# A change to a kernel

A Trainium2 kernel in raw Bass. Each change is traced through the code before it is run; then its result is given, and at the end why.

## The inputs

From the reference program:

~~~python
kernel_name = 'mk_decoder_preln_d1_seqx_r4_b5a06d'
~~~

The reference program's inputs, by name, type and shape:

~~~text
x: float32 [8, 256, 512]
ctx_1024: float32 [8, 256, 256]
fside_BxSx2_0: float32 [8, 256, 2]
L0_attn_wqkv: float32 [1536, 512]
L0_attn_wg: float32 [512, 512]
L0_attn_wo: float32 [512, 512]
L0_attn_gn_weight: float32 [8]
L0_attn_gn_bias: float32 [8]
L0_xattn_Wq: float32 [512, 512]
L0_xattn_Wkv: float32 [256, 1024]
L0_xattn_Wout: float32 [512, 512]
L0_xattn_bout: float32 [512]
L0_ffn_gate_w: float32 [8, 512]
L0_ffn_expert_fc1: float32 [8, 352, 512]
L0_ffn_expert_fc2: float32 [8, 352, 512]
L0_ffn_expert_proj: float32 [8, 512, 352]
L0_ffn_shared_fc1: float32 [1408, 512]
L0_ffn_shared_fc2: float32 [1408, 512]
L0_ffn_shared_proj: float32 [512, 1408]
L0_ffn_shared_gate_w: float32 [1, 512]
~~~

## The kernel

This version passes the check below. Parts that the changes do not touch are left out, as marked.

~~~python
from contextlib import ExitStack
import concourse.bass as bass
import numpy as np
from concourse import mybir
FP32 = mybir.dt.float32
FP32R = mybir.dt.float32r
FP16 = mybir.dt.float16
BF16 = mybir.dt.bfloat16
I32 = mybir.dt.int32
ALU = mybir.AluOpType
ACT = mybir.ActivationFunctionType
AX = mybir.AxisListType
P = 128
B, S, C = 8, 256, 512
NT = B * S // P
# ... lines 16 to 18 left out
RH, RD, ROT = 8, 64, 32
XH, XD, CTXW = 32, 16, 256
CKT = CTXW // P
E, FE, FS = 8, 352, 1408
SLOTS = (2 * NT * P + E - 1 + E * (P - 1)) // P
def as_f32(ap):
    return ap.bitcast(FP32)
def matmul3(nc, out, left, right, start, stop):
    (lh, ll), (rh, rl) = left, right
    nc.tensor.matmul(out, ll, rh, start=start, stop=False)
    nc.tensor.matmul(out, lh, rl, start=False, stop=False)
    return nc.tensor.matmul(out, lh, rh, start=False, stop=stop)
# ... lines 31 to 37 left out
class First:
    def __init__(self, nc):
        def sb(stack, name, shape, dt=FP32):
            return stack.enter_context(nc.sbuf_tensor("a_first_" + name, shape, dt))
        with ExitStack() as view:
            self.xh, self.xl = (sb(view, k, [P, KT, S], FP32R) for k in ("xh", "xl"))
            self.ch, self.cl = (sb(view, k, [P, CKT, S], FP32R) for k in ("ch", "cl"))
            self.craw = sb(view, "craw", [P, CKT, S])
            ac, hi, bs = sb(view, "ac", [P, 2, 2, S]), sb(view, "hi", [P, 2, 2, S], FP32R), sb(view, "bs", [P, 2, 2, S])
        with ExitStack() as view:
            sb(view, "under_lo", [P, 2 * KT * S + 3 * CKT * S + 2 * 4 * S])
# ... lines 49 to 62 stand in the diff
    held = []
    with ExitStack() as mem:
        def sb(name, shape, dt=FP32):
            return mem.enter_context(nc.sbuf_tensor("a_" + name, shape, dt))
        def sem(name):
            held.append(nc.alloc_semaphore("a_" + name))
            return held[-1]
        raw = table
        with nc.sbuf_tensor("a_q_hi", [P, 2, 2, S], FP32R) as q_hi:
            pass
        qT, kT = sb("qT", [P, KT, S]), sb("kT", [P, KT, S])
        wh, wl = [slots[k] for k in (0, 3, 6, 8, 2)], [slots[k] for k in (1, 4, 7, 9, 5)]
        qwh, kvh, qwl, kvl = (slots[k] for k in (0, 1, 3, 4))
# ... lines 76 to 80 left out
        first.xn = xn
# ... lines 82 to 87 left out
        with nc.sbuf_tensor("a_csr", [P, 2, NT, P], FP32) as csr:
# ... lines 89 to 92 left out
        with ExitStack() as view:
            view.enter_context(nc.sbuf_tensor("a_q_under_lo", [P, 4, 2, S], FP32))
# ... lines 95 to 112 left out
        def pb(name, shape):
            return mem.enter_context(nc.psum_tensor("a_" + name, shape, FP32))
        tp = pb("tp", [P, KT, S])
        gemm = pb("gemm", [P, 2, C])
        sc = pb("sc", [P, 2, 512])
        rt = pb("rt", [P, KT, S])
# ... lines 119 to 134 left out
        gemm_done, gemm_act = sem("gemm_done"), sem("gemm_act")
# ... lines 136 to 141 left out
        y_done, z_done, zh_done, zl_done = sem("y_done"), sem("z_done"), sem("zh_done"), sem("zl_done")
# ... lines 143 to 149 left out
        def _(sp):
# ... lines 151 to 174 left out
            for which in range(2):
                for g in range(B):
                    sp.dma_start(pack_dram[g, which, 3 * XD:3 * XD + 2, :, :, :].rearrange("r h c (a s) -> (r h c a) s", a=TB),
                                 fix[:, which, :]).then_inc(fix_out, 16)
# ... lines 179 to 184 left out
            sp.wait_ge(gemm_done, 8 * B)
            sp.dma_start(first.craw[:, :, :], ctx_dram[0, :, :, :]).then_inc(ctx0_in, 16)
            sp.wait_ge(cl0_done, 1)
            sp.dma_start(first.craw[:, :, :], ctx_dram[1, :, :, :]).then_inc(first.ctx_in, 16)
            for n in range(4):
                which, c = n // 2, n % 2
                landed = out0[max(n - 1, 0)]
                for split, done, terms in ((hi0, rh0_done, ((0, 2), (0, 1))[which]), (lo0, rl0_done, ((1,), (2,))[which])):
                    sp.wait_ge(done, n + 1)
                    for x in terms:
                        sp.dma_start(pack_dram[0, which, x * XD:(x + 1) * XD, :, c, :].rearrange("(r i) h s -> (i h) r s", r=2),
                                     as_f32(split[which][:, :, c, :])).then_inc(landed, 16)
                if n == 2:
                    sp.wait_ge(fix_out, 32 * B)
# ... lines 199 to 206 stand in the diff
            def transpose_x(b, first):
                pe.wait_ge(xn_done, b + 1)
                if not first:
                    pe.wait_ge(k_done, b)
                for t in range(TB):
                    for k in range(KT):
                        last = nc.tensor.transpose(tp[:, k, t * P:(t + 1) * P], xn[:, t, k * P:(k + 1) * P], ident[:, :])
                last.then_inc(tx_done, 1)
            def gemm_chunk(b, c, first, ks=range(KT)):
                if 0 in ks and (not first or c >= 2):
                    if first:
# ... lines 218 to 224 left out
                bank = gemm[:, c % 2, :]
# ... lines 226 to 228 left out
                if c >= 6:
# ... lines 230 to 234 left out
                    last.then_inc(gemm_done, 1)
# ... lines 236 to 258 left out
            def ret(b, p):
                pe.wait_ge(sd_done, b * 4 + p + 2)
                if p == 0:
                    pe.wait_ge(y_done, b + 1)
                for j, at, cols in ((0, slice(0, S), slice(0, S)), (1, slice(P, S), slice(S, 384))):
                    for e in range(2):
                        h = 2 * p + e
                        last = nc.tensor.matmul(rt[e * RD:(e + 1) * RD, p, at], vraw[:, j, h * RD:(h + 1) * RD],
                                                sd[:, p % 2, e, cols], start=j == 0, stop=j == 1)
                last.then_inc(ret_done, 1)
            def transpose_q(b):
# ... lines 270 to 272 left out
                for t in range(TB):
                    for k in range(KT):
                        last = nc.tensor.transpose(tp[:, k, t * P:(t + 1) * P], qk[:, 0, t, k * P:(k + 1) * P], ident[:, :])
                last.then_inc(tq_done, 1)
            def transpose_k(b):
                pe.wait_ge(rot_added, b * 4 + 4)
                pe.wait_ge(gemm_act, b * 8 + 4)
                pe.wait_ge(q_done, b + 1)
                for t in range(TB):
# ... lines 282 to 287 stand in the diff
                    pe.wait_ge(zl_done, b * 2 + 2 + half)
                    for t in range(TB):
                        if half == 0:
                            pe.wait_ge(kq_read, 3 + t)
                        for k in range(2 * half, 2 * half + 2):
                            last = matmul3(nc, gemm[:, t, :], (zh[:, k, t * P:(t + 1) * P], zl[:, k, t * P:(t + 1) * P]),
# ... lines 294 to 337 left out
            def body(b, lead):
                if lead:
                    output(b - 1)
                for p in range(KT):
                    if p == 0:
                        pe.wait_ge(xl_done, b + 2)
                    gemm_chunk(b + 1, p, False, (0, 1))
                    if p + 1 < KT:
                        scores(b, p + 1)
                    gemm_chunk(b + 1, p, False, (2, 3))
                    ret(b, p)
                gemm_chunk(b + 1, 4, False)
                transpose_q(b + 1)
                gemm_chunk(b + 1, 5, False, (0, 1))
                pe.wait_ge(gst_done, b + 1)
                nc.tensor.matmul(sc[:, 0, 0:2 * KT], blk[:, :], gm[:, :, :], start=True, stop=True).then_inc(gmm_done, 1)
                gemm_chunk(b + 1, 5, False, (2, 3))
                transpose_k(b + 1)
                gemm_chunk(b + 1, 6, False)
                transpose_x(b + 2, False)
                gemm_chunk(b + 1, 7, False)
                scores(b + 1, 0)
            def last_body(b):
# ... lines 361 to 372 left out
                nc.tensor.matmul(sc[:, 0, 0:2 * KT], blk[:, :], gm[:, :, :], start=True, stop=True).then_inc(gmm_done, 1)
                first_q(0)
                turn_table(4)
                turn_table(5)
# ... lines 377 to 390 stand in the diff
            first_turn(0).then_inc(tile_tx, 1)
            run_in(4)
            pe.wait_ge(xn_done, 1)
            first_turn(1).then_inc(tx_done, 1)
            run_in(12)
            pe.wait_ge(tile_xl, 1)
            for c in range(8):
# ... lines 398 to 400 left out
                if c == 4:
                    transpose_q(0)
                if c == 5:
                    transpose_k(0)
# ... lines 405 to 410 stand in the diff
            with pe.Fori(1, B - 2) as b:
                body(b, True)
            body(B - 2, True)
            last_body(B - 1)
        @block.vector
        def _(dve):
            def tile_at(b, t):
                return X[:, t, :] if isinstance(b, int) and b == B else X[:, b * TB + t, :]
# ... lines 419 to 435 left out
            def x_low(b, high=xh, low=xl):
                dve.wait_ge(xh_done, b + 1)
                nc.vector.tensor_tensor(low[:, :, :], tp[:, :, :], as_f32(high[:, :, :]), ALU.subtract).then_inc(xl_done, 1)
            def first_take(which, n):
                dve.wait_ge(kq_mm, 2 * which + n + 1)
# ... lines 441 to 443 left out
                src = gemm[:, n, :].rearrange("p (r s) -> p r s", s=S)
# ... lines 445 to 448 left out
            def rotate(c, gb, first=False):
# ... lines 450 to 452 left out
                t, which = c % 2, c // 2
                src = gemm[:, c % 2, :].rearrange("p (h d) -> p h d", h=RH)
# ... lines 455 to 528 left out
            def body(b, lead, base):
                own = Chain(dve, dve_own, 0 if isinstance(b, int) else OWN, b, base)
                x_low(b + 1)
                decayed(b, 0)
                cap_gate(b)
                if lead:
                    add_output(b - 1)
                decayed(b, 1)
                numerators(b)
                rotate(0, b + 1)
                decayed(b, 2)
                dve.wait_ge(d_done, b + 1)
                reciprocals((0, 1))
                rotate(1, b + 1)
                if not lead:
                    dve.wait_ge(x_in[2], 16)
                statistics(own, b + 2)
                decayed(b, 3)
                reciprocals((2, 3))
                group_stats(b, 1, 0)
                group_stats(b, 1, 1)
                rotate(2, b + 1)
                reciprocals((4, 5))
                own.step(reciprocals((6, 7)))
                rotate(3, b + 1)
                group_stats(b, 3, 2)
                own.step(group_stats(b, 3, 3))
                group_sums(own)
                gate_products(own)
                variances(own, b)
                coefficients(own, b)
                normalize(b + 2)
                dve.wait_ge(y_done, b + 2)
                dve.wait_ge(mish_done, b + 1)
                nc.vector.tensor_tensor(z[:, :, :], y[:, :, :], mish[:, :, :], ALU.mult)\
                    .then_inc(z_done, 1)
                if isinstance(b, int) and b == B - 2:
                    next_low_half(0)
                    next_low_half(1)
                return base + own.n
# ... lines 569 to 632 left out
            def first_low_x(t, high, done):
                dve.wait_ge(high, 1)
                at = slice(t * P, (t + 1) * P)
# ... lines 636 to 685 left out
        def _(act):
            def chunk_out(c, gb):
                act.wait_ge(gemm_done, gb * 8 + c + 1)
                bank = gemm[:, c % 2, :]
                if c < 4:
                    src = bank.rearrange("p (h d) -> p h d", h=RH)[:, :, ROT:RD]
                    dst = qk[:, c // 2, c % 2, :].rearrange("p (h d) -> p h d", h=RH)[:, :, ROT:RD]
                    nc.scalar.copy(dst, src).then_inc(gemm_act, 1)
                elif c < 6:
                    nc.scalar.copy(vraw[:, c - 4, :], bank).then_inc(gemm_act, 1)
                else:
                    g = 2 * (c - 6)
                    nc.scalar.copy(graw[:, g:g + 2, :].rearrange("p m s -> p (m s)"), bank).then_inc(gemm_act, 1)
            def q_out(b):
                act.wait_ge(tq_done, b + 1)
                nc.scalar.copy(qT[:, :, :], tp[:, :, :]).then_inc(q_done, 1)
            def k_out(b):
                act.wait_ge(tk_done, b + 1)
                nc.scalar.copy(kT[:, :, :], tp[:, :, :]).then_inc(k_done, 1)
            def next_high(n):
                act.wait_ge(next_in[n], 16)
                nc.scalar.copy(slots[1 - n], raw[:, n, :]).then_inc(next_done, 1)
            def normed(b):
                act.wait_ge(coef_done, b + 1)
                for m in range(KT):
                    last = nc.scalar.activation(y[:, m, :], rt[:, m, :], ACT.Identity, bias=gb[:, m:m + 1], scale=ga[:, m:m + 1])
                last.then_inc(y_done, 1)
# ... lines 713 to 721 stand in the diff
                for c in range(5):
                    chunk_out(c, b + 1)
                q_out(b + 1)
                if isinstance(b, int) and b == B - 2:
                    next_high(0)
                chunk_out(5, b + 1)
                k_out(b + 1)
                normed(b)
                if isinstance(b, int) and b == B - 2:
                    next_high(1)
                act.wait_ge(mish_done, b + 1)
                chunk_out(6, b + 1)
                act.wait_ge(z_done, b + 1)
                act.wait_ge(added, b * 2 + 1)
                for m in (slice(0, 2), slice(2, 4)):
                    nc.scalar.copy(zh[:, m, :], z[:, m, :]).then_inc(zh_done, 1)
                chunk_out(7, b + 1)
            def last_body(b):
                act.wait_ge(tx_done, B + 1)
                nc.scalar.copy(first.xh[:, :, :], tp[:, :, :]).then_inc(xh_done, 1)
                act.wait_ge(ctx0_in, 16)
                nc.scalar.copy(first.ch[:, :, :], first.craw[:, :, :]).then_inc(ch0_done, 1)
# ... lines 744 to 751 left out
                def table_out(a, z):
                    for g in range(a, z):
                        act.wait_ge(tab_mm, g + 1)
                        nc.scalar.copy(table[:, :, g * S:(g + 1) * S], tp[:, g % 2 * 2:g % 2 * 2 + 2, :]).then_inc(tab_read, 1)
# ... lines 756 to 763 left out
                for half, m in enumerate((slice(0, 2), slice(2, 4))):
                    act.wait_ge(z_done, b + 1 + half)
                    nc.scalar.copy(zh[:, m, :], z[:, m, :]).then_inc(zh_done, 1)
# ... lines 767 to 769 left out
            def high_piece(n):
                c, cols = part(n)
                act.wait_ge(raw_in[n], 16)
                nc.scalar.copy(wh[c][:, cols], raw[:, c % 2, cols]).then_inc(wh_done, 1)
            def first_high_x(t, turned, done):
                act.wait_ge(turned, 1)
                at = slice(t * P, (t + 1) * P)
                nc.scalar.copy(xh[:, :, at], (tp, rt)[t][:, :, at]).then_inc(done, 1)
# ... lines 778 to 782 left out
            chunk_out(0, 0)
            chunk_out(1, 0)
            high_piece(3)
            chunk_out(2, 0)
            chunk_out(3, 0)
            high_piece(4)
            chunk_out(4, 0)
            q_out(0)
            high_piece(5)
# ... lines 792 to 799 stand in the diff
        @block.gpsimd
        def _(pool):
            def flat(a):
                return a[:, :, :].rearrange("p m s -> p (m s)")
# ... lines 804 to 816 left out
            def first_sum(which, n):
                pool.wait_ge(kq_read, 2 * which + n + 1)
# ... lines 819 to 821 left out
            def first_low(which, n):
                pool.wait_ge(rh0_done, 2 * which + n + 1)
                nc.gpsimd.tensor_tensor(lo0[which][:, :, n, :], ac0[which][:, :, n, :], as_f32(hi0[which][:, :, n, :]), ALU.subtract)\
                    .then_inc(rl0_done, 1)
            def body(b):
                denominators(b)
                pool.wait_ge(tk_done, b + 1)
                rotated(0, b + 1)
                rotated(1, b + 1)
                root(b + 2)
                rotated(2, b + 1)
                rotated(3, b + 1)
                group_root(b)
                for half, m in enumerate((slice(0, 2), slice(2, 4))):
                    pool.wait_ge(zh_done, b * 2 + (1 + half))
                    nc.gpsimd.tensor_tensor(zl[:, m, :], z[:, m, :], as_f32(zh[:, m, :]), ALU.subtract).then_inc(zl_done, 1)
# ... lines 838 to 870 left out
def cross_attention(nc, X, Wa, Wb, first, csT, wb_dram, ctx_dram, bout_dram, pack_dram, ident, held, final, lead, ws_dram, gate_dram, const_dram, tri_dram):
    VW = 32
    HP = XH // 2
    with ExitStack() as mem:
        def sb(name, shape, dt=FP32):
            return mem.enter_context(nc.sbuf_tensor("b_" + name, shape, dt))
        def sem(name):
            return nc.alloc_semaphore("b_" + name)
        wh, wl = Wa[:, 0:3, :], Wa[:, 3:6, :]
        qT, kT = (Wb[:, 2 * n:2 * n + 2, :].rearrange("p a (m s) -> p (a m) s", s=S) for n in range(2))
        xh = sb("xh", [P, KT, S], FP32R)
        xn = sb("xn", [P, TB, C])
        ch, cl = sb("ch", [P, CKT, S], FP32R), sb("cl", [P, CKT, S], FP32R)
# ... lines 884 to 887 left out
        at = sb("at", [P, 2, S])
        attn = sb("attn", [P, TB, C])
        ah, al = xh, xl
        vn = sb("vn", [P, TB, C])
        ac = sb("ac", [P, 2, 2, S])
        with nc.sbuf_tensor("b_bs", [P, 2, 2, S], FP32) as bs:
            pass
        lo = sb("lo", [P, 2, 2, S], FP32R)
        hi = sb("hi", [P, 2, 2, S], FP32R)
# ... lines 897 to 907 left out
        def pb(name, shape):
            return mem.enter_context(nc.psum_tensor("b_" + name, shape, FP32))
        rt = pb("rt", [P, 4, 512])
# ... lines 911 to 913 left out
        raw_in, bout_in, ctx_in = sem("raw_in"), sem("bout_in"), first.ctx_in
# ... lines 915 to 917 left out
        ready, chunk_in = sem("ready"), first.chunk_in
        var_done, rstd_done, xn_done = sem("var_done"), sem("rstd_done"), sem("xn_done")
        ch_done, cl_done, fvar_done, frstd_done = sem("ch_done"), sem("cl_done"), sem("fvar_done"), sem("frstd_done")
        gm_mm, gm_read = [sem("gm_mm0"), sem("gm_mm1")], [sem("gm_read0"), sem("gm_read1")]
# ... lines 922 to 928 left out
        block = mem.enter_context(nc.Block())
# ... lines 930 to 932 left out
                (-10, "q", 0, (0, 1)), (-9, "q", 0, (2,)), (-8, "q", 0, (3,)), (-8, "q", 1, (0,)), (-7, "q", 1, (1,)), (-6, "q", 1, (2, 3)),
                (27, "o", 0, (0,)), (27, "o", 1, (0,)), (-4, "v", 0, (0, 1)), (-3, "v", 1, (0,)), (-2, "v", 1, (1,)),
                (30, "w", 0, (0, 1)), (31, "w", 0, (2, 3))]
        PARTS = {"x": 1, "k": 2, "q": 4, "v": 2, "o": 1, "w": 4}
# ... lines 937 to 942 stand in the diff
        def uses(g, what, n):
            place = [use[1:] for use in ORDER].index((what, n))
            ahead = ORDER[place][0] // T
            total, per = 0, 0
            for m, use in enumerate(ORDER):
                if m % 2 == place % 2:
                    more, done = ahead - use[0] // T + (m <= place), int(use[1] in AHEAD)
                    if isinstance(g, int):
# ... lines 951 to 953 left out
            return total if isinstance(g, int) else g * per + total
# ... lines 955 to 969 left out
        def over(engine):
            for what in ("q", "v"):
                engine.wait_ge(gm_read[BANK[what, 1]], uses(B - 1, what, 1))
        def fresh(g):
            return isinstance(g, int) and g <= 0
# ... lines 975 to 979 left out
        def _(sp):
# ... lines 981 to 983 left out
            def rotated_out(g, n):
                which, c = n // 2, n % 2
                for split, done, out, terms in ((hi, rh_done, hi_out, ((0, 2), (0, 1))[which]), (lo, rl_done, lo_out, ((1,), (2,))[which])):
                    sp.wait_ge(done, g * 4 + (n - 3))
                    sp.sem_inc(ready, 1)
                    for x in terms:
                        sp.dma_start(pack_dram[g, which, x * XD:(x + 1) * XD, :, c, :].rearrange("(r i) h s -> (i h) r s", r=2),
                                     as_f32(split[:, :, c, :])).then_inc(out[c], 16)
            def chunk(g, f):
                c = f // 2
                if f % 2 == 0 and not fresh(g):
                    sp.wait_ge(hi_out[c], g * 64)
                    sp.sem_inc(ready, 1)
                    sp.wait_ge(lo_out[c], g * 32)
                    sp.sem_inc(ready, 1)
                if fresh(g) and f == 3:
                    sp.wait_ge(cl_done, 1)
                if fresh(g) and f == 2:
                    sp.wait_ge(first.last_out, 48)
                    for n in range(2):
                        sp.wait_ge(gm_read[BANK["v", n]], uses(0, "v", n))
                if not fresh(g):
                    sp.wait_ge(st_mm, (g - 1) * HP + (4 * f + 4))
                first.load_chunk(sp, (kT, qT), pack_dram, g, f)
            def maxima(g, k):
                sp.wait_ge(mt_done, g * 4 + (k + 1))
                for c in range(2):
                    for e in range(2):
                        row = 64 * e + 48 + c
                        sp.dma_start(as_f32(qT[row:row + 1, 4 * k:4 * k + 4, :]),
                                     as_f32(mT[8 * c + e:8 * c + e + 7:2, k % 2, :])).then_inc(m_moved[k % 2], 16)
            def lead_loads():
                over(sp)
                sp.dma_start(lead.wraw[0][:, 1, :], ws_dram[0, :, :]).then_inc(lead.raw_in[0], 16)
                sp.dma_start(lead.graw[:, :, :], gate_dram).then_inc(lead.const_in, 16)
                sp.dma_start(lead.const[:, :], const_dram).then_inc(lead.const_in, 16)
                sp.dma_start(lead.tri[:, :], tri_dram).then_inc(lead.const_in, 16)
# ... lines 1021 to 1033 stand in the diff
                    for n, step in enumerate(SUMS):
                        for d in due(i, live, step + 2):
                            if not fresh(b + d):
                                rotated_out(b + d, n)
                    for f in range(4):
                        for d in due(i, live, 4 * f - 4):
# ... lines 1040 to 1045 stand in the diff
        def _(pe):
# ... lines 1047 to 1052 stand in the diff
                    pe.wait_ge(mx_done, p)
                for t in range(TB):
                    for e in range(2):
                        r = slice(64 * e, 64 * e + 3 * XD + 2)
                        last = nc.tensor.matmul(rt[:, row_bank(g, p) + e, t * S:(t + 1) * S], qT[r, p, t * P:(t + 1) * P], kT[r, p, :], start=True, stop=True)
                last.then_inc(row_mm, 1)
            def logits(g, p):
# ... lines 1060 to 1062 left out
                if fresh(g) and p == 0:
                    pe.wait_ge(mx_done, LAGS + 1)
                pe.wait_ge(e_done, g * HP + (p + 1))
                for j in range(TB):
                    for e in range(2):
                        r = slice(64 * e, 64 * e + 3 * XD + 2)
# ... lines 1069 to 1088 left out
            def turn_maxima(g, k):
                pe.wait_ge(nm_done, g * 4 + (k + 1))
                for t in range(TB):
                    last = nc.tensor.transpose(av[:, S + t * P:S + (t + 1) * P], nm[:, t, :], ident[:, :])
                last.then_inc(mt_mm, 1)
            def use(g, what, n, parts):
                bank = BANK[what, n]
# ... lines 1096 to 1143 left out
                if PARTS[what] - 1 in parts:
                    last.then_inc(gm_mm[bank], 1)
            def lead_turn(t):
                pe.wait_ge(lead.xn_done, t + 1)
                if t < 2:
                    for n in range(2):
                        pe.wait_ge(gm_read[BANK["w", n]], uses(B - 2, "w", n))
# ... lines 1151 to 1169 left out
            def lead_up():
                pe.wait_ge(lead.w_done, 1)
                for m in range(KT):
                    o = slice(m * P, (m + 1) * P)
                    matmul3(nc, lead.products[:, 0, :], (lead.w[0][:, 0, o], lead.w[0][:, 1, o]), (lead.xh[0][:, m, :], lead.xl[0][:, m, :]),
                            m == 0, m == KT - 1)
            def body(b, live):
                for i in range(T):
# ... lines 1178 to 1191 stand in the diff
                        lead_turn(i - 4)
                    if isinstance(b, int) and b == B and i == 10:
                        lead_router((0, 1))
                    for d, q in quads(i, live, LAGV):
                        values(b + d, q)
                    for step, what, n, parts in PLAN:
# ... lines 1198 to 1208 stand in the diff
        def _(dve):
            def bn_first(g):
                nc.vector.bn_stats(out=st[:, 0, :], in_=X[:, g * TB, :])
# ... lines 1212 to 1224 left out
            def take(g, what, n):
                bank = BANK[what, n]
                src = gm[:, bank, :]
                a = slice(n % 2 * P, (n % 2 + 1) * P)
                if what in ("x", "o"):
                    high, low, done, ahead = (xh, xl, xh_done, 1) if what == "x" else (ah, al, ah_done, 0)
                    dve.wait_ge(done, g * 2 + (n + 1 - 2 * ahead))
                    nc.vector.tensor_tensor(low[:, :, a], src.rearrange("p (m s) -> p m s", s=P), as_f32(high[:, :, a]), ALU.subtract)\
                        .then_inc(gm_read[bank], 1)
                elif what in ("k", "q"):
                    dve.wait_ge(gm_mm[bank], uses(g, what, n))
# ... lines 1236 to 1240 left out
                    last.then_inc(gm_read[bank], 1)
                elif what == "w":
                    dve.wait_ge(gm_mm[bank], uses(g, what, n))
# ... lines 1244 to 1260 left out
            def group(g, q, own):
                dve.wait_ge(attn_done, g * 8 + (q + 1))
                dve.wait_ge(nat_done, g * 8 + (q + 1))
                src = nat[:, 0:S].rearrange("p (q d) -> p q d", d=VW)
# ... lines 1265 to 1284 left out
            def body(b, live):
                if isinstance(b, int):
                    own = Chain(dve, dve_own, base=counted["n"])
                else:
                    own = Chain(dve, dve_own, PER, b, counted["n"] - 2 * PER)
                for i in range(T):
                    if isinstance(b, int) and b == B:
                        if i == 0:
                            lead_shift()
                        if 6 <= i < 10:
                            lead_low(i - 6)
                        if i == 14:
                            lead_low(4)
                            lead_low(5)
                    for step, what, n in ENDS:
                        for d in due(i, live, step + 1):
                            if not (fresh(b + d) and step < 0):
                                take(b + d, what, n)
                    for d, p in pairs(i, live, 0):
                        maximum(b + d, p)
                    for k in range(4):
                        for d in due(i, live, 4 * k + 3):
                            negate(b + d, k, own)
                    for d, q in quads(i, live, LAGV + 1):
                        group(b + d, q, own)
                    for d in due(i, live, -16):
                        if not fresh(b + d) and not second(b + d):
                            bn_first(b + d)
                    for d in due(i, live, -15):
                        if not fresh(b + d) and not second(b + d):
                            statistics(b + d, own)
                    for t in range(TB):
                        for d in due(i, live, -14 + t):
                            if not fresh(b + d) and not second(b + d):
                                normalize(b + d, t)
                    if not (isinstance(b, int) and b > B):
                        for d in due(i, live, 45):
                            final_first(b + d, own)
                        for d in due(i, live, 46):
                            final_statistics(b + d, own)
                if isinstance(b, int):
                    counted["n"] += own.n
                else:
                    assert own.n == PER, own.n
                    counted["n"] += (B - 3) * PER
# ... lines 1330 to 1334 left out
            def lead_low(t):
                dve.wait_ge(lead.xh_done, t + 1)
                at = slice(t % 4 * P, (t % 4 + 1) * P)
# ... lines 1338 to 1340 left out
            dve.sem_inc(mx_done, 1)
            for done in (var_done, rstd_done, xn_done):
                dve.sem_inc(done, 1)
            bodies(dve, body)
        @block.scalar
        def _(act):
            def take(g, what, n):
                bank = BANK[what, n]
                src = gm[:, bank, :]
                a = slice(n % 2 * P, (n % 2 + 1) * P)
                if what in ("x", "o", "v"):
                    act.wait_ge(gm_mm[bank], uses(g, what, n))
                if what == "x":
                    if n == 0 and not (isinstance(g, int) and g < 3):
                        for t in range(TB):
                            act.wait_ge(gm_mm[BANK["w", t]], uses(g - 3, "w", t))
                    if n == 0 and second(g):
                        act.wait_ge(first.last_out, 48)
                    nc.scalar.copy(xh[:, :, a], src.rearrange("p (m s) -> p m s", s=P)).then_inc(xh_done, 1)
                elif what == "o":
                    if n == 0 and not (isinstance(g, int) and g + 2 >= B):
                        for c in range(2):
                            act.wait_ge(gm_mm[BANK["q", c]], uses(g + 2, "q", c))
                    nc.scalar.copy(ah[:, :, a], src.rearrange("p (m s) -> p m s", s=P)).then_inc(ah_done, 1)
# ... lines 1365 to 1371 stand in the diff
                nc.scalar.copy(ch[:, :, :], landed[:, :, :]).then_inc(ch_done, 1)
            def high_rows(g, n):
                act.wait_ge(summed, g * 4 + (n - 3))
                if not (second(g) and n < 2):
                    act.wait_ge(hi_out[n % 2], g * 64 + (-32 if n >= 2 else -64))
                nc.scalar.copy(hi[:, :, n % 2, :], ac[:, :, n % 2, :]).then_inc(rh_done, 1)
            def maxima_out(g, k):
                act.wait_ge(mt_mm, g * 4 + (k + 1))
                if not (fresh(g) and k < 2):
                    act.wait_ge(m_moved[k % 2], g * 128 + k // 2 * 64)
                nc.scalar.copy(mT[:, k % 2, :], av[0:32, S:2 * S]).then_inc(mt_done, 1)
            def values_out(g, q):
                act.wait_ge(av_done, g * 8 + (q + 3))
                nc.scalar.copy(at[:, q % 2, :], av[:, 0:S]).then_inc(at_done, 1)
            def exponentials(g, p):
# ... lines 1387 to 1390 left out
                nc.scalar.activation(pf[:, s:s + 2, :], rt[:, 2:4, :], ACT.Exp, scale=XD ** -0.5, bias=zero[:, :]).then_inc(e_done, 1)
# ... lines 1392 to 1396 left out
            def lead_high(t):
                act.wait_ge(lead.tx_done, t + 1)
                at = slice(t % 4 * P, (t % 4 + 1) * P)
                turned = (gm[:, t % 2, :] if t < 4 else lead.products[:, 2 + t % 2, :]).rearrange("p (m s) -> p m s", s=P)
                nc.scalar.copy(lead.xh[t // 4][:, :, at], turned).then_inc(lead.xh_done, 1)
            def body(b, live):
                for i in range(T):
                    if isinstance(b, int) and b == 0:
                        if i == 12:
                            act.wait_ge(raw_in, 16)
                            nc.scalar.copy(wh[:, 2, :], raw[:, :]).then_inc(wh_done, 1)
                        if i in (1, 2):
                            take(0, "v", i - 1)
                    if isinstance(b, int) and b == B:
                        if 1 <= i < 5:
                            lead_normal(i - 1)
                        if 5 <= i < 9:
                            lead_high(i - 5)
                        if i == 0:
                            act.wait_ge(lead.const_in, 48)
                            nc.scalar.copy(lead.gwh[:, :, :], lead.graw[:, :, :]).then_inc(lead.gwh_done, 1)
                    for step, what, n in ENDS:
                        for d in due(i, live, step + 1):
                            if not (fresh(b + d) and step < 0):
                                take(b + d, what, n)
                    for d in due(i, live, -16):
                        if not fresh(b + d):
                            high_context(b + d)
                    for d, p in pairs(i, live, LAGS):
                        exponentials(b + d, p)
                    for n, step in enumerate(SUMS):
                        for d in due(i, live, step + 1):
                            if not fresh(b + d):
                                high_rows(b + d, n)
                    for k in range(4):
                        for d in due(i, live, 4 * k + 4):
                            maxima_out(b + d, k)
                    for d, q in quads(i, live, LAGV):
                        values_out(b + d, q)
                    if isinstance(b, int) and b == B and i == 9:
                        for t in range(4, 8):
                            lead_normal(t)
                    if isinstance(b, int) and b == B and i == 13:
                        lead_high(4)
                        lead_high(5)
# ... lines 1442 to 1444 left out
        def _(pool):
# ... lines 1446 to 1452 left out
            def low_context(g):
                pool.wait_ge(ch_done, g)
                landed = first.craw if second(g) else craw
                nc.gpsimd.tensor_tensor(cl[:, :, :], landed[:, :, :], as_f32(ch[:, :, :]), ALU.subtract).then_inc(cl_done, 1)
            def sum_rows(g, n):
                use = ROTATED[n]
                pool.wait_ge(gm_read[BANK[use]], uses(g, *use))
# ... lines 1460 to 1462 left out
            def low_rows(g, n):
                pool.wait_ge(rh_done, g * 4 + (n - 3))
                c = n % 2
                nc.gpsimd.tensor_tensor(lo[:, :, c, :], ac[:, :, c, :], as_f32(hi[:, :, c, :]), ALU.subtract).then_inc(rl_done, 1)
            def copy_values(g):
                for t in range(TB):
                    pool.wait_ge(gm_read[BANK["v", t]], uses(g, "v", t))
                if not fresh(g):
                    pool.wait_ge(av_done, g * 8 + 2)
                nc.gpsimd.tensor_tensor(vp[:, :, 0:XD], vn[:, :, :].rearrange("p t (h d) -> p (t h) d", d=XD),
                                        zero[:, :].rearrange("p (a b) -> p a b", b=1).to_broadcast([P, TB * XH, XD]), ALU.add).then_inc(v_read, 1)
# ... lines 1474 to 1481 left out
            def lead_split(k):
# ... lines 1483 to 1486 left out
                nc.gpsimd.tensor_tensor(w_k[:, 1, :], raw_k[:, 1, :], as_f32(w_k[:, 0, :]), ALU.subtract).then_inc(lead.w_done, 1)
            def body(b, live):
                for i in range(T):
                    if isinstance(b, int) and b == B and i == 0:
                        pool.wait_ge(nm_done, 4 * B)
                        lead_split(0)
                        pool.wait_ge(lead.gwh_done, 1)
# ... lines 1494 to 1500 stand in the diff
                        nc.gpsimd.memset(vp[:, :, XD:XD + 1], 1.0).then_inc(presets, 1)
                    for d in due(i, live, -16):
                        if not fresh(b + d):
                            low_context(b + d)
                    for d in due(i, live, -15):
                        if not fresh(b + d) and not second(b + d):
                            root(b + d)
                    if not (isinstance(b, int) and b > B):
                        for d in due(i, live, 47):
                            final_root(b + d)
                    for n, step in enumerate(SUMS):
                        for d in due(i, live, step + 1):
                            if not fresh(b + d):
                                low_rows(b + d, n)
                        for d in due(i, live, step):
                            if not fresh(b + d):
                                sum_rows(b + d, n)
                    for d in due(i, live, 1):
                        add_bias(b + d)
                    for d in due(i, live, 9):
                        copy_values(b + d)
                    if isinstance(b, int) and b == 0 and i == 13:
                        pool.wait_ge(wh_done, 1)
                        nc.gpsimd.tensor_tensor(wl[:, 2, :], raw[:, :], as_f32(wh[:, 2, :]), ALU.subtract).then_inc(wl_done, 1)
# ... lines 1525 to 1527 left out
            pool.sem_inc(e_done, 1)
            pool.sem_inc(av_done, 2)
            pool.sem_inc(attn_done, 1)
            nc.clear_and_free_semaphores(held)
            bodies(pool, body)
class Lead:
    def __init__(self, nc):
        def sb(stack, name, shape, dt=FP32):
            return stack.enter_context(nc.sbuf_tensor("c_" + name, shape, dt))
# ... lines 1537 to 1551 left out
            sb(view, "first", [P, NT, C])
# ... lines 1553 to 1559 left out
        with nc.psum_tensor("c_lead", [P, 4, C], FP32) as products:
            self.products = products
        self.raw_in = [nc.alloc_semaphore("c_raw_in%d" % k) for k in range(3)]
        (self.const_in, self.high_done, self.w_done, self.gwh_done, self.gwl_done, self.shift_done, self.xn_done,
         self.tx_done, self.xh_done, self.xl_done) = (
            nc.alloc_semaphore("c_" + k) for k in ("const_in", "high_done", "w_done", "gwh_done", "gwl_done", "shift_done", "xn_done",
                                                   "tx_done", "xh_done", "xl_done"))
def feed_forward(nc, X, final, row_tables, lead, ws_dram, we_dram, ident, out_dram):
# ... lines 1568 to 1572 left out
    NOW = STEPS - HELD * G
# ... lines 1574 to 1576 left out
    EW = UP + PJ
    PW = 3 * C
    RING = 3
# ... lines 1580 to 1582 left out
    with ExitStack() as mem:
        def sb(name, shape, dt=FP32, stack=mem):
            return stack.enter_context(nc.sbuf_tensor("c_" + name, shape, dt))
        def pb(name, shape, stack=mem):
            return stack.enter_context(nc.psum_tensor("c_" + name, shape, FP32))
        def sem(name):
            return nc.alloc_semaphore("c_" + name)
# ... lines 1590 to 1638 left out
        with ExitStack() as view:
            rt = pb("rt", [P, 4, P], view)
# ... lines 1641 to 1790 left out
        def _(dve):
# ... lines 1792 to 1796 left out
            count, weight = const[:, 72:112], const[:, 112:152]
            def low_x(a, b):
                for t in range(a, b):
                    dve.wait_ge(xh_done, t + 1)
                    at = slice(t % 4 * P, (t % 4 + 1) * P)
# ... lines 1802 to 1851 left out
            def positions():
                at = base[:, :].rearrange("p (o e) -> p o e", o=1).to_broadcast([P, NT, E])
# ... lines 1854 to 1871 left out
            def hidden(n):
                dve.wait_ge(s_done, n + 1)
                into = s[:, n % 2, :] if n < NOW else held_raw(n)
# ... lines 1875 to 2108 left out
        def _(pe):
# ... lines 2110 to 2193 left out
            def expert_up(n, half):
# ... lines 2195 to 2202 left out
                at = ((owner + 2) % RING) * (2 * EW)
# ... lines 2204 to 2218 left out
            def expert_down(n):
# ... lines 2220 to 2224 left out
                at = ((owner + 2) % RING) * (2 * EW)
# ... lines 2226 to 2327 left out
def decoder_layer(nc, ins, out_dram):
    with ExitStack() as mem:
        X = mem.enter_context(nc.sbuf_tensor("residual", [P, NT, C], FP32))
        ident = mem.enter_context(nc.sbuf_tensor("identity", [P, P], FP32))
# ... lines 2332 to 2335 left out
        with ExitStack() as attn:
            table = attn.enter_context(nc.sbuf_tensor("table", [P, 2, NT * P], FP32))
            Wa = attn.enter_context(nc.sbuf_tensor("weights_a", [P, 6, 2048], FP32R))
            first = First(nc)
            Wb = attn.enter_context(nc.sbuf_tensor("weights_b", [P, 4, 2048], FP32R))
            packs = [Wb[:, 2 * n:2 * n + 2, :].rearrange("p a (m s) -> p (a m) s", s=S) for n in (1, 0)]
# ... lines 2342 to 2361 left out
~~~

## The check

Each version is built for the chip and then run in the instruction-level simulator with its race detector on. The run must end, and the outputs must be finite and agree with the reference within bounds. A version can fail by a data race, a semaphore race, a deadlock, NaN or inf, wrong values, a read of memory that it has not written, or a refusal by the build. The simulator fills memory that was never written with NaN and refuses most reads of bytes that still belong to an earlier tile. The race detector takes semaphore waits and drains, with what follows from them, as order. Queue order serves between TensorE's matmuls and transposes, except in the row-tile case below; on another engine it does not order a compute instruction's write after an earlier compute instruction's read, whatever the distance. It also counts as data races, when nothing orders them, two engines on one PSUM bank and 32-partition quadrant, reads included; two matmuls from different row tiles of one tiling mode into one bank and quadrant; and two Pool instructions in which different Q7 cores both read or both write the same 16 partitions, the cores being counted from each operand's start partition. A wait on an engine's compute instruction covers its earlier compute instructions. Most reads of SBUF or PSUM bytes last written under another tensor's name are refused, padding included.

## Change 1, to the kernel above

~~~diff
--- before.py
+++ after.py
@@ -49,14 +49,21 @@
             lo = sb(view, "lo", [P, 2, 2, S], FP32R)
         self.kset = [ac, hi, bs, lo]
         self.xn = None
+        self.v_bank = 1
+        with ExitStack() as view:
+            view.enter_context(nc.psum_tensor("a_first_under_v", [P, 6 + self.v_bank, C], FP32))
+            self.v = view.enter_context(nc.psum_tensor("a_first_v", [P, C], FP32))
         self.chunk_in = [nc.alloc_semaphore("b_chunk_in%d" % f) for f in range(4)]
         self.ctx_in, self.last_out = nc.alloc_semaphore("b_ctx_in"), nc.alloc_semaphore("b_last_out")
+        self.rest_in = nc.alloc_semaphore("b_rest_in")
     def load_chunk(self, sp, packs, pack_dram, g, f):
+        self.load_pairs(sp, packs, pack_dram, g, f, 0, 4, self.chunk_in[f])
+    def load_pairs(self, sp, packs, pack_dram, g, f, lo, hi, landed):
         for e in range(2):
-            at = slice(f % 2 * 8 + e, f % 2 * 8 + 8, 2)
+            at = slice(f % 2 * 8 + 2 * lo + e, f % 2 * 8 + 2 * hi, 2)
             for which, packed in enumerate(packs):
-                sp.dma_start(as_f32(packed[64 * e:64 * e + 3 * XD + 2, 4 * f:4 * f + 4, :]), pack_dram[g, which, :, at, f // 2, :])\
-                    .then_inc(self.chunk_in[f], 16)
+                sp.dma_start(as_f32(packed[64 * e:64 * e + 3 * XD + 2, 4 * f + lo:4 * f + hi, :]), pack_dram[g, which, :, at, f // 2, :])\
+                    .then_inc(landed, 16)
 def retention(nc, X, slots, first, packs, table, x_dram, wa_dram, decay_dram, rot_dram, gn_dram, blk_dram, ident, ident_dram,
               wb_dram, ctx_dram, pos_dram, freq_dram, pack_dram, zero_dram, row_tables):
     TWO_PI = 2.0 * np.pi
@@ -199,8 +206,8 @@
                     sp.wait_ge(kq_mm, 4)
                     sp.wait_ge(out0[0], 96)
                     sp.wait_ge(out0[1], 48)
-                    first.load_chunk(sp, packs, pack_dram, 0, 0)
-            first.load_chunk(sp, packs, pack_dram, 0, 1)
+                    first.load_pairs(sp, packs, pack_dram, 0, 0, 0, 1, first.chunk_in[0])
+                    first.load_pairs(sp, packs, pack_dram, 0, 0, 1, 4, first.rest_in)
             sp.wait_ge(filled, 32 * SLOTS)
         @block.tensor
         def _(pe):
@@ -282,6 +289,11 @@
                     for k in range(KT):
                         last = nc.tensor.transpose(tp[:, k, t * P:(t + 1) * P], qk[:, 1, t, k * P:(k + 1) * P], ident[:, :])
                 last.then_inc(tk_done, 1)
+            def first_v():
+                pe.wait_ge(y_done, B + 1)
+                for m in range(CKT):
+                    o = (2 * m + 1) * C
+                    matmul3(nc, first.v[:, :], (first.ch[:, m, 0:P], first.cl[:, m, 0:P]), (kvh[:, o:o + C], kvl[:, o:o + C]), m == 0, m == CKT - 1)
             def last_output(b):
                 for half in range(2):
                     pe.wait_ge(zh_done, b * 2 + 1 + half)
@@ -377,14 +389,15 @@
                 first_q(1)
                 turn_table(6)
                 turn_table(7)
+                first_v()
                 last_output(b)
             def first_turn(t):
                 for k in range(KT):
                     last = nc.tensor.transpose((tp, rt)[t][:, k, t * P:(t + 1) * P], xn[:, t, k * P:(k + 1) * P], ident[:, :])
                 return last
-            def run_in(count):
+            def run_in(count, into=gemm[:, 1, 0:P]):
                 for k in range(count):
-                    nc.tensor.transpose(gemm[:, 1, 0:P], ident[:, :], ident[:, :])
+                    nc.tensor.transpose(into, ident[:, :], ident[:, :])
             pe.wait_ge(ident_in, 16)
             run_in(8)
             pe.wait_ge(tile_xn, 1)
@@ -405,6 +418,7 @@
                 if c == 6:
                     transpose_x(1, False)
             scores(0, 0, True)
+            run_in(16, rt[:, 0, 0:P])
             pe.wait_ge(wl_done, NPIECE)
             pe.wait_ge(const_in, 48)
             body(0, False)
@@ -713,9 +727,13 @@
             def first_high(which, n):
                 act.wait_ge(summed0, 2 * which + n + 1)
                 nc.scalar.copy(hi0[which][:, :, n, :], ac0[which][:, :, n, :]).then_inc(rh0_done, 1)
-            def body(b):
+            def body(b, gate=False):
                 act.wait_ge(tx_done, b + 2)
+                if gate:
+                    act.wait_ge(gemm_done, 8)
                 nc.scalar.copy(xh[:, :, :], tp[:, :, :]).then_inc(xh_done, 1)
+                if gate:
+                    chunk_out(7, b)
                 act.wait_ge(gc_done, b + 1)
                 act.wait_ge(zl_done, b * 2 + 1)
                 nc.scalar.activation(u[:, :, :], gc[:, :, :], ACT.Exp).then_inc(u_done, 1)
@@ -792,8 +810,8 @@
             chunk_out(5, 0)
             k_out(0)
             chunk_out(6, 0)
-            chunk_out(7, 0)
-            with act.Fori(0, B - 2) as b:
+            body(0, True)
+            with act.Fori(1, B - 2) as b:
                 body(b)
             body(B - 2)
             last_body(B - 1)
@@ -937,6 +955,7 @@
         ORDER = [use[:3] for use in PLAN if 0 in use[3]]
         ENDS = [use[:3] for use in PLAN if PARTS[use[1]] - 1 in use[3]]
         BANK = {use[1:]: n % 2 for n, use in enumerate(ORDER)}
+        assert BANK["v", 0] == first.v_bank
         AHEAD = ("x", "k", "q")
         ROTATED = (("k", 0), ("k", 1), ("q", 0), ("q", 1))
         SUMS = (-12, -10, -7, -5)
@@ -1021,13 +1040,13 @@
                 sp.dma_start(lead.wraw[1][:, 1, :], ws_dram[1, :, :]).then_inc(lead.raw_in[1], 16)
             def body(b, live):
                 for i in range(T):
-                    if isinstance(b, int) and b == B - 1 and i == 1:
-                        lead_loads()
                     if isinstance(b, int) and b == 0 and i == 3:
                         sp.dma_start(raw[:, :], wb_dram[2, :, :]).then_inc(raw_in, 16)
                     for k in range(4):
                         for d in due(i, live, 4 * k + 5):
                             maxima(b + d, k)
+                    if isinstance(b, int) and b == B - 1 and i == 1:
+                        lead_loads()
                     for d in due(i, live, -14):
                         if not (isinstance(b, int) and (b + d + 1 >= B or b + d == 0)):
                             context(b + (d + 1))
@@ -1040,6 +1059,7 @@
                             if f >= 2 or not fresh(b + d):
                                 chunk(b + d, f)
             sp.dma_start(bout[:, :], bout_dram).then_inc(bout_in, 16)
+            first.load_chunk(sp, (kT, qT), pack_dram, 0, 1)
             bodies(sp, body)
             sp.wait_ge(ctx_in, 16 * B)
         @block.tensor
@@ -1047,6 +1067,8 @@
             def rows(g, p):
                 if p % 4 == 0:
                     pe.wait_ge(chunk_in[p // 4], g * 64 + 64)
+                if fresh(g) and p == 1:
+                    pe.wait_ge(first.rest_in, 64)
                 if not (fresh(g) and p < LAGS):
                     pe.wait_ge(mx_done, g * HP + (p + 1))
                 elif p >= 2:
@@ -1178,14 +1200,15 @@
                     for d, p in pairs(i, live, 0):
                         rows(b + d, p)
                     if isinstance(b, int) and b == 0 and i < 2:
-                        use(0, "v", i, (0, 1))
+                        use(0, "v", 1, (i,))
                     for d, p in pairs(i, live, LAGS):
                         logits(b + d, p)
                     for d, q in quads(i, live, LAGV + 1):
                         turn_values(b + d, q)
                     for k in range(4):
                         for d in due(i, live, 4 * k + 4):
-                            turn_maxima(b + d, k)
+                            if not (fresh(b + d) and k == 0):
+                                turn_maxima(b + d, k)
                         for d in due(i, live, 4 * k + 5):
                             pe.wait_ge(mt_done, (b + d) * 4 + (k + 1))
                     if isinstance(b, int) and b == B and 4 <= i < 8:
@@ -1198,11 +1221,14 @@
                         for d in due(i, live, step):
                             if not (fresh(b + d) and step < 0):
                                 use(b + d, what, n, parts)
+                    if isinstance(b, int) and b == 0 and i == 4:
+                        turn_maxima(0, 0)
                     if isinstance(b, int) and b == B and i == 11:
                         lead_router((2, 3))
                     if isinstance(b, int) and b == B and i == 12:
                         lead_turn_later(4)
                         lead_turn_later(5)
+            pe.sem_inc(gm_mm[first.v_bank], 1)
             bodies(pe, body)
             lead_up()
         @block.vector
@@ -1365,7 +1391,7 @@
                 elif what == "v":
                     if not fresh(g):
                         act.wait_ge(v_read, g)
-                    nc.scalar.copy(vn[:, n, :], src).then_inc(gm_read[bank], 1)
+                    nc.scalar.copy(vn[:, n, :], first.v[:, :] if fresh(g) and n == 0 else src).then_inc(gm_read[bank], 1)
             def high_context(g):
                 act.wait_ge(ctx_in, g * 16)
                 landed = first.craw if second(g) else craw
@@ -1494,7 +1520,7 @@
                         nc.gpsimd.tensor_tensor(lead.gwl[:, :, :], lead.graw[:, :, :], as_f32(lead.gwh[:, :, :]), ALU.subtract)\
                             .then_inc(lead.gwl_done, 1)
                         lead_split(1)
-                    if isinstance(b, int) and b == 0 and i == 6:
+                    if isinstance(b, int) and b == 0 and i == 2:
                         pool.wait_ge(first.last_out, 48)
                         nc.gpsimd.memset(vp[:, :, :], 0.0).then_inc(presets, 1)
                         pool.wait_ge(presets, 4)
~~~

### Trace

**Step 1. The hunks in order.**
- H1: `First` gains `v_bank = 1`, PSUM tensors `a_first_under_v` [P, 7, C] and `a_first_v` [P, C], semaphore `rest_in`, and `load_pairs`, which `load_chunk` calls with (0, 4).
- H2: retention SP loads chunk 0 as pair 0 (`chunk_in[0]`) and pairs 1 to 3 (`rest_in`); the load of chunk 1 leaves.
- H3, H4: `first_v()` writes `first.v` before `last_output(b)`; `run_in` takes a target.
- H5: `run_in(16, rt[:, 0, 0:P])` after `scores(0, 0, True)`.
- H6, H7: ACT `chunk_out(7, 0)` moves into `body(0, True)` behind the `xh` copy, with a wait `gemm_done >= 8`; the loop starts at 1.
- H8: assert on `BANK["v", 0]`.
- H9: `lead_loads()` moves behind `maxima`.
- H10: chunk 1 is loaded at the start of cross-attention SP.
- H11: `rows(0, 1)` waits `rest_in >= 64`.
- H12: `use(0, "v", 1, (i,))` replaces `use(0, "v", i, (0, 1))`; `turn_maxima(0, 0)` moves to the end of step 4; `pe.sem_inc(gm_mm[1], 1)`.
- H13: ACT `take(0, "v", 0)` reads `first.v`.
- H14: the Pool memset of `vp` moves from `i == 6` to `i == 2`.

**Step 2. Banks (H1).** `under_v` is 7 × 2 KiB, so `first.v` is bank 7, and both are released at once. With allocation in order, retention holds `tp` (4 × 256 × 4 = 4 KiB) in banks 0–1, `gemm` 2–3, `sc` 4–5, `rt` 6–7. `first.v` therefore lies over `rt[:, 2:4, :]`. In cross-attention `rt` [P, 4, 512] is banks 0–3; the allocations of `gm`, `av` and `nat` are left out. The arithmetic `6 + v_bank` puts `first.v` on `gm[:, 1]` if `gm` is banks 6–7, which cannot be confirmed from print.

**Step 3. Loads (H1, H2, H11).** For f = 0, pairs (0, 1): e = 0 gives `slice(0, 2, 2)` = head 0, e = 1 gives `slice(1, 2, 2)` = head 1, into column 0:1. Pairs (1, 4): heads 2, 4, 6 and 3, 5, 7 into columns 1:4. With (0, 4) the slice ends at `f % 2 * 8 + 8`, as before. Each call issues 2 × 2 DMAs × 16 = 64. `rows(0, 0)` waits `chunk_in[0] >= 64`, `rows(0, 1)` waits `rest_in >= 64`, and pairs 2 and 3 follow on the same sequencer. For g = 1, `chunk(1, 0)` brings `chunk_in[0]` to 128 = `g * 64 + 64`. `rest_in` is allocated outside `held`, so the clear does not touch it. The counts agree.

**Step 4. Chunk 1 (H10).** Are its sources in `pack_dram[0]` landed? f = 1 reads c = 0, heads 8 to 15. Those come from n = 0 and n = 2, which count into `out0[0]` (48 from n = 0, 48 from n = 1) and `out0[1]` (48 from n = 2). SP passed `out0[0] >= 96`, `out0[1] >= 48` and `fix_out >= 256` earlier in its own stream. The n = 3 stores still in flight write c = 1 only. `rows(0, 4)` keeps its wait on `chunk_in[1] >= 64`, so the read stays behind the load.

**Step 5. `first_v` against earlier users of bank 7 (H3).** Is `rt` still being read? PE waits `y_done >= B + 1` = 9. `normed(b)` brings `y_done` to b + 2 (DVE: `dve.wait_ge(y_done, b + 2)`), so 9 is `normed(7)`. It waits `coef_done`, and `coefficients` stands after the `group_stats` calls in the DVE `body`. The last bodies of DVE and ACT are partly left out; whether `normed(7)` depends on anything after `first_v` cannot be seen, but `last_output` waits `zh_done`, which follows `z_done` and so `y_done`. The new wait is thus weaker than one that PE meets next anyway. The operands `first.ch`, `first.cl`, `kvh`, `kvl` are FP32R in SBUF, the output 512 fp32 columns, one bank. m = 0 sets `start`, m = 1 ends the group. The waits for `kvl` and `cl0_done` stand in left-out lines before `first_q(0)`.

**Step 6. The read of `first.v` (H12, H13).** `take(0, "v", 0)` waits `gm_mm[1] >= uses(0, "v", 0)`. The removed `use(0, "v", 0, ..)` gave one increment on `gm_mm[1]`; `pe.sem_inc` now gives it, so the value is still 1. For `("v", 1)`, parts (0,) at i = 0 and (1,) at i = 1: `PARTS["v"] - 1 in parts` holds once, one increment on `gm_mm[0]`. Counts match. The Trainium skill, page "PSUM — Partial Sum Buffer", states that an increment from a sequencer instruction does not signal completion of a matmul. The `sem_inc` therefore does not itself order the read. `first_v` precedes the matmuls of `last_output`, and a wait on a later PE instruction covers it; the end of the retention block and the increments of `last_output` are left out. The bytes are written and read under the same name `a_first_v`, provided cross-attention PE writes no bank 7 before step 1; it now uses only the bank of `("v", 1)`, the other parity.

**Step 7. `run_in(16, rt[:, 0, 0:P])` (H5).** Who used `rt` before? `first_turn(1)` writes it, and then ACT (`first_high_x(1, ..)`) and DVE (`first_low_x`) read it. The eight chunk GEMMs of batch 0 need both halves of `xh` and `xl`, and DVE's low step waits on ACT's high step (`dve.wait_ge(high, 1)`); PE's wait for the second half is in left-out lines 398 to 400, and `ret(0, 0)` needs the same order. After the transposes, `ret(0, 0)` writes `rt[.., 0, ..]` with `start` at j = 0, in TensorE queue order. No other engine reads `rt` until `ret_done`. The default target `gemm[:, 1, 0:P]` is unchanged.

**Step 8. ACT body 0 (H6, H7).** The removed `chunk_out(7, 0)` carried the wait `gemm_done >= 8`, which guarded the overwrite of `xh` against chunk 7 of batch 0; the gate restores it. Cycle? PE issues `transpose_x(1)` at c = 6, chunk 7, then `scores(0, 0)`, none of which needs `chunk_out(7, 0)`. In `body(0)` PE waits `xl_done >= 2`, from DVE `x_low(1)`, from the ACT copy: all reachable. Chunk 1 of batch 1 reuses `gemm[:, 1]` behind `gemm_act`, whose order of increments is unchanged (chunk 7 is the eighth). ACT reads banks 0–1 before `x_low`, then bank 3 while DVE reads `tp`: different banks. Readers of `graw` sit in left-out lines. Bodies run 0, 1 to 5, 6, then the last: eight in all.

**Step 9. `turn_maxima(0, 0)` (H12).** With T = 16, `due(.., 4)` is step 4, so it stays in the step but moves behind `values` and the plan uses. PE's wait `mt_done >= 1` is at step 5, after it. ACT's `maxima_out(0, 0)` at step 4 follows `take`, `exponentials` and `high_rows`. Group 0 has no `values` until LAGV, and plan uses of group 1 at step 4 (step −12) depend on takes of step 4 or earlier, none of which waits for `turn_maxima(0, 0)`. No cycle shows, and `mt_mm` still counts 1, 2, 3, 4.

**Step 10. H8, H9, H14.** The start of PLAN is left out; the assert cannot be counted, though `("v", 0)` and `("v", 1)` are adjacent printed entries. `lead_loads` keeps `over(sp)` and only moves later within the step, after `maxima` at step 17 (k = 3). The memset keeps `first.last_out >= 48`, which depends on retention stores only. `copy_values(0)` at step 9 remains later, and the `presets` waits move with the block.

**Step 11. Weighing.** No fault follows from the printed lines. The riskiest new access is the write of `first.v` over `rt` bank 7, closed by `pe.wait_ge(y_done, B + 1)`. Next is its read behind a bare `sem_inc`, whose cover lies in unprinted lines; a data race there is the main residual risk, then the assert. The forecast is a pass.

Verdict before the run: it passes the check (chance of passing: 66 in 100).

### Result

The version passed the check.

## Why change 1 passed

A near version read memory that it had not written, or went out of bounds:

~~~text
RuntimeError: Attempt to read data for psum tensor b_gm (id: 9) accessed memory that's potentially conflicting with
  - a_rt (line 118, 
~~~

From that version to this one:

~~~diff
--- before.py
+++ after.py
@@ -51,4 +51,7 @@
         self.xn = None
         self.v_bank = 1
+        with ExitStack() as view:
+            view.enter_context(nc.psum_tensor("a_first_under_v", [P, 6 + self.v_bank, C], FP32))
+            self.v = view.enter_context(nc.psum_tensor("a_first_v", [P, C], FP32))
         self.chunk_in = [nc.alloc_semaphore("b_chunk_in%d" % f) for f in range(4)]
         self.ctx_in, self.last_out = nc.alloc_semaphore("b_ctx_in"), nc.alloc_semaphore("b_last_out")
@@ -289,8 +292,7 @@
             def first_v():
                 pe.wait_ge(y_done, B + 1)
-                into = rt[:, 2 * first.v_bank:2 * first.v_bank + 2, :].rearrange("p k s -> p (k s)")
                 for m in range(CKT):
                     o = (2 * m + 1) * C
-                    matmul3(nc, into, (first.ch[:, m, 0:P], first.cl[:, m, 0:P]), (kvh[:, o:o + C], kvl[:, o:o + C]), m == 0, m == CKT - 1)
+                    matmul3(nc, first.v[:, :], (first.ch[:, m, 0:P], first.cl[:, m, 0:P]), (kvh[:, o:o + C], kvl[:, o:o + C]), m == 0, m == CKT - 1)
             def last_output(b):
                 for half in range(2):
@@ -1390,5 +1392,5 @@
                     if not fresh(g):
                         act.wait_ge(v_read, g)
-                    nc.scalar.copy(vn[:, n, :], src).then_inc(gm_read[bank], 1)
+                    nc.scalar.copy(vn[:, n, :], first.v[:, :] if fresh(g) and n == 0 else src).then_inc(gm_read[bank], 1)
             def high_context(g):
                 act.wait_ge(ctx_in, g * 16)
~~~

The weakest place was the v product that `first_v()` writes during retention and that cross-attention reads in `take(0, "v", 0)`. The check's stated rule decides it: most reads of bytes last written under another tensor's name are refused.

In the near version the matmuls wrote `rt[:, 2 * first.v_bank:2 * first.v_bank + 2, :]`, which belongs to `a_rt`. ACT then read `src = gm[:, bank, :]`, which belongs to `b_gm`. The message names those two tensors, a read of `b_gm` against `a_rt`. It names no instruction, but this copy is the only read of `b_gm` that differs between the two versions.

The passing version allocates `a_first_v` behind a pad of [P, 7, C], which is 7 × 2 KiB per partition and so puts it at bank 7. It uses that one name on both sides: `matmul3(nc, first.v[:, :], ...)` and `first.v[:, :] if fresh(g) and n == 0 else src`.

The overwrite of `rt[:, 2:4, :]` stays behind `pe.wait_ge(y_done, B + 1)`, which `normed(7)` meets at 9.

By the bank count both versions write bank 7, and the refusal concerns names. Neither was run on a chip. There, the `pe.sem_inc` by itself, with no wait or drain between, would be no completion signal for the matmuls, as the Trainium skill's "PSUM — Partial Sum Buffer" states for sequencer instructions. The order of the read rests on lines that are left out.

The trace in hindsight. Step 6 decided it with "written and read under the same name `a_first_v`", backed by the bank count of step 2 and the `y_done` wait of step 5. 

Several steps rested on left-out lines or a guess. Step 2 guessed that `gm` is banks 6–7; the message shows only that `b_gm` overlaps `a_rt`. Step 5 lacked the waits for `kvl` and `cl0_done`, step 6 the cover for the `sem_inc`, and step 7 PE's wait for the second half of `xl`. Step 9 assumed T = 16, and step 10 could not count the assert.

The run settles that the assert holds and that the race detector finds the read of `first.v` ordered. It does not show which line orders it.

To carry over. When a change moves a matmul into an earlier phase and a later phase reads the result from PSUM, check that writer and reader use one tensor name for those bytes. Check also that the write waits for the last reader of the tensor it overlays.
